# A change to a kernel

A Trainium2 kernel in raw Bass. Each change is traced through the code before it is run; then its result is given, and at the end why.

## The inputs

From the reference program:

~~~python
kernel_name = 'mk_cond_seq_d2_seqx_r8_58cd03'
~~~

The reference program's inputs, by name, type and shape:

~~~text
x: float32 [2, 512, 128]
cond_1024: float32 [2, 128]
L0_cond_ln1_g: float32 [128]
L0_cond_ln1_b: float32 [128]
L0_cond_ln2_g: float32 [128]
L0_cond_ln2_b: float32 [128]
L0_cond_ada_w: float32 [128, 768]
L0_cond_ada_b: float32 [768]
L0_cond_grid_wq: float32 [128, 128]
L0_cond_grid_wk: float32 [128, 128]
L0_cond_grid_wv: float32 [128, 128]
L0_cond_grid_wo: float32 [128, 128]
L0_cond_reg_wq: float32 [128, 128]
L0_cond_reg_wk: float32 [128, 128]
L0_cond_reg_wv: float32 [128, 128]
L0_cond_reg_wo: float32 [128, 128]
L0_cond_ent_wq: float32 [128, 128]
L0_cond_ent_wk: float32 [128, 128]
L0_cond_ent_wv: float32 [128, 128]
L0_cond_ent_wo: float32 [128, 128]
L0_cond_sem_wq: float32 [128, 128]
L0_cond_sem_wk: float32 [128, 128]
L0_cond_sem_wv: float32 [128, 128]
L0_cond_sem_wo: float32 [128, 128]
L0_cond_fus_wg: float32 [512, 4]
L0_cond_fus_bg: float32 [4]
L0_cond_fus_wo: float32 [128, 128]
L0_cond_ffn_w1: float32 [128, 512]
L0_cond_ffn_w2: float32 [512, 128]
L0_cond_ffn_w3: float32 [128, 512]
L1_cond_norm_g: float32 [128]
L1_cond_norm_b: float32 [128]
L1_cond_Wq: float32 [128, 128]
L1_cond_bq: float32 [128]
L1_cond_Wk: float32 [128, 128]
L1_cond_bk: float32 [128]
L1_cond_Wv: float32 [128, 128]
L1_cond_bv: float32 [128]
L1_cond_emb_W: float32 [128, 256]
L1_cond_emb_b: float32 [256]
L1_cond_sn_g: float32 [128]
L1_cond_sn_b: float32 [128]
L1_cond_out_W: float32 [128, 128]
L1_cond_out_b: float32 [128]
~~~

## The kernel

This version passes the check below. Parts that the changes do not touch are left out, as marked.

~~~python
from contextlib import ExitStack
import concourse.bass as bass
from concourse import mybir
F32 = mybir.dt.float32
BF16 = mybir.dt.bfloat16
ALU = mybir.AluOpType
ACT = mybir.ActivationFunctionType
AX = mybir.AxisListType
P = 128
B, S, D = 2, 512, 128
T = B * S
NT = T // P
QT = S // P
H, DH = 16, 8
G = 4
NG = H // G
F = 512
FT = F // P
SCALE = 1.0 / DH ** 0.5
TERMS = 6
DATA = TERMS * DH
MROW = 64
OUTS = 16 * 2 * 3
LOADS = 16 * (2 + 1)
ROWS = MROW + 3 * G
STEPS = 2 * B * NG
VW = 32
WARM = 20
LOOPED = STEPS // 4 - 1
C_GAIN, C_BIAS, C_NG, C_NB, C_BK, C_COND, C_ADA, C_END = 0, 3, 6, 7, 8, 9, 11, 17
A_W, A_GW, A_ID, A_HM, A_LM, A_END = 17, 17 + 768, 17 + 1024, 17 + 1152, 17 + 1280, 17 + 1304
R_G, R_BQ, R_BV, R_OB, R_COND, R_FB, R_END = 0, 256, 384, 512, 640, 896, 900
W_WO, W_FWO, W_FWG, W_W1, W_W3, W_W2, W_QV, W_K, W_OUT, W_END = (
    0, 512, 640, 656, 1168, 1680, 2192, 2448, 2576, 2704)
def program(nc, x, pk_a, pk_b, pk_c, rows, cst_bf, stk_c, stk_o, out):
    ctx = ExitStack()
    with ctx:
        def sb(name, shape, dt=F32):
            return ctx.enter_context(nc.sbuf_tensor(name, shape, dt))
        def sem(name):
            return ctx.enter_context(nc.semaphore(name))
        qk_dram = [[nc.dram_tensor(f"qk_{t}{s}", [B * NG, G, DH, TERMS, S], BF16).ap() for s in "kq"] for t in "gs"]
        x_sb = sb("x_sb", [P, NT, D])
        pa = sb("pa", [P, A_END])
        wb = sb("wb", [P, 1536])
        wc = sb("wc", [P, W_END])
        rw = sb("rw", [P, R_END])
        cb = sb("cb", [P, 2 * P], BF16)
        stk = sb("stk", [ROWS, 4, 2, G, S], BF16)
        nxb = sb("nx", [P, B, S])
        nxs = sb("nxs", [P, B, S])
        vc = sb("vc", [P, 2, B * NG, QT, G * DH])
        vb = sb("vb", [P, 4, QT, G, VW])
        prod = sb("prod", [P, 5 * NT * D])
        parts_mem = sb("parts", [P, 4, 3, B, S], BF16)
        kv = sb("kv", [P, 5, 2, NT, D])
        ql = sb("ql", [P, 2, NT, D])
        o_sb = sb("o_sb", [P, 2, QT, B * NG + 1, G * DH])
        oev = sb("oev", [P, S])
        mneg = sb("mneg", [P, 2, G * QT])
# ... lines 61 to 82 left out
        pv = prod[:, :].rearrange("p (n t d) -> p n t d", n=5, t=NT)
        o_loc = pv[:, 1:4:2]
        woT_sb = oev[:, :].rearrange("p (i c) -> p i c", i=4)
        ident = pa[:, A_ID:A_ID + P]
        hmask = pa[:, A_HM:A_HM + P]
        lmask = pa[:, A_LM:A_LM + 3 * NT]
        ident_b, diag_b = cb[:, 0:P], cb[:, P:2 * P]
        oT_sb = kvf[:, 0:2048].rearrange("p (n i c) -> p n i c", n=QT, i=4)
        xh = kvf[:, 2048:3072].rearrange("p (t d) -> p t d", t=NT)
        nT = kvf[:, 3072:4096].rearrange("p (b s) -> p b s", b=B)
        th = kvf[:, 4096:5120].rearrange("p (n s) -> p n s", n=2)
        hv = kvf[:, 5120:6144].rearrange("p (n s) -> p n s", n=2)
        q_sb = kvf[:, 6144:7168].rearrange("p (t d) -> p t d", t=NT)
        v_sb = kvf[:, 7168:8192].rearrange("p (t d) -> p t d", t=NT)
        ctx_sb = kvf[:, 8192:8448].rearrange("p (b d) -> p b d", b=B)
        kx = kvf[:, 8448:9472].rearrange("p (b s) -> p b s", b=B)
        u_sb = a_buf.rearrange("p n g s -> p (n g s)").rearrange("p (f b s) -> p f b s", f=FT, b=B)
        kt_sb = prod[:, 0:1024].rearrange("p (t d) -> p t d", t=NT)
        qT_sb = prod[:, 1024:2048].rearrange("p (b s) -> p b s", b=B)
        hT = prod[:, 2048:3072].rearrange("p (b s) -> p b s", b=B)
        t4 = prod[:, 3072:4096].rearrange("p (b s) -> p b s", b=B)
        xgb = prod[:, 4096:5120].rearrange("p (t d) -> p t d", t=NT)
        rowmx = ql[:, 0].rearrange("p t d -> p (t d)")
        gate = rowmx[:, 0:32].rearrange("p (k j c) -> p k j c", k=NT // 2, j=2)
        gate_r = rowmx[:, 32:48].rearrange("p (k n j) -> p k n j", k=NT // 2, n=2)
        gate_3 = rowmx[:, 48:80].rearrange("p (k j c) -> p k j c", k=NT // 2, j=2)
        qmx = rowmx[:, 96:224].rearrange("p (b c) -> p b c", b=B)
        qsm = rowmx[:, 224:352].rearrange("p (b c) -> p b c", b=B)
        ksm = rowmx[:, 352:368].rearrange("p (b c) -> p b c", b=B)
        cgb = rowmx[:, 368:624].rearrange("p (b d) -> p b d", b=B)
        cgh = rowmx[:, 624:880].rearrange("p (b d) -> p b d", b=B)
        OUT_BANKS = ((0, 1, 7), (2, 3, 4), (0, 1, 7), (0, 1, 7))
        OW = D + 4
        LAST = ((0, 1, 7), (2, 3, 4))
        ps = ctx.enter_context(nc.psum_tensor("ps", [P, 8, 512], F32))
        def bank(i):
            return ps[:, i, :]
        names = """warm_in warmed x0_in x1_in pa_in wqk_in wb_in wo_in wc_in rw_in cst_in grid0_out sem0_out grid1_out sem1_out kv_moved out_done
          dve_chain act_chain gp_chain tanh_c siluT silb_ready ada_mm gr_mm ga_ready gr_ready var1 rstd1 xh1_ready xT1
          nx_ready nxs_ready qk_mm part1 resid1 part2 part3 tok_mm tok_act ones_set
          primed s_ready s_max split_step m_split mt_ready mt_evac st_ready st_free a_free o_evac ot_ready o_norm o_rec
          loc_scores loc_max loc_soft loc_exp loc_sum loc_inv loc_out
          woT woT_sb fold_mm fold_sb oT oT_sb p_mm logits gate_exp x1_step
          var2 rstd2 xh2_ready xT2 nx2 h_mm h_tanh h_v u_ready y_mm x2_done
          var3 rstd3 xh3_ready xT3 nx3 qv_mm k_mm q_max qv_ready q_exp k_max k_exp kt_mm kt_sb ctx_mm ctx_sb qT qT_sb
          yl_mm var4 rstd4 xh4_ready xT4 h4 h4_tanh u4 z_mm o_ready gb_ready""".split()
        sm = {n: sem(n) for n in names}
        load_done = [sem(f"load_done{u}") for u in range(4)]
        v_done = [sem(f"v_done{u}") for u in range(4)]
        m_done = [sem(f"m_done{u}") for u in range(4)]
        def chainer(eng, s):
            count = [0]
            def link(ins):
                count[0] += 1
                ins.then_inc(s, 1)
                eng.wait_ge(s, count[0])
            return link
        block = ctx.enter_context(nc.Block())
        qk_out = [[sm["grid0_out"], sm["grid1_out"]], [sm["sem0_out"], sm["sem1_out"]]]
        @block.sync
        def _(sp):
# ... lines 144 to 156 left out
            def parts_out(i):
                b, n = i // 4, i % 4
                ty, side = n // 2, n % 2
                dst = qk_dram[ty][side].rearrange("(b g) h d j q -> b (g h d) j q", b=B)[b]
                runs = ((5, 1, 0), (3, 2, 0), (0, 3, 0)) if side else ((0, 3, 0), (3, 2, 1), (5, 1, 2))
                for k, (j0, c, first) in enumerate(runs):
                    sp.wait_ge(sm[f"part{k + 1}"], i + 1)
                    src = parts_mem[:, n, first:first + (c if side else 1), b, :]
                    sp.dma_start(dst[:, j0:j0 + c, :], src if side else src.broadcast_to([P, c, S])) \
                        .then_inc(qk_out[ty][b], 16)
            def load(u, bg):
                for side in range(2):
                    src = qk_dram[u % 2][side].rearrange("n h d j q -> n (d j) h q")
                    sp.dma_start(stk[0:DATA, u, side, :, :], src[bass.ds(bg, 1)].rearrange("o r h q -> (o r) h q")) \
                        .then_inc(load_done[u], 16)
                sp.dma_start(stk[MROW:ROWS, u, 1, :, :].rearrange("r h q -> r (h q)"), stk_o[:, G * S:2 * G * S]) \
                    .then_inc(load_done[u], 16)
            def max_rows(step, u):
                sp.wait_ge(sm["mt_evac"], step + 1)
                sp.dma_start(stk[MROW:ROWS, u, 1, :, :],
                             mrow[:, u % 2, :].unsqueeze(1).broadcast_to([3 * G, G, S])).then_inc(m_done[u], 16)
            def neighbours():
                sp.wait_ge(sm["tok_act"], 3 * NT)
                for slot, to, at, edge, tile_to, tile_at in ((0, 1, 0, 0, 1, 0), (2, 0, 1, P - 1, 0, 1)):
                    far = P - 1 - edge
                    end = (NT - 1) * (edge > 0)
                    for dst, src in ((kv[to:to + P - 1, slot], kv[at:at + P - 1, 1]),
                                     (kv[edge:edge + 1, slot, :, tile_to:tile_to + NT - 1],
                                      kv[far:far + 1, 1, :, tile_at:tile_at + NT - 1]),
                                     (kv[edge:edge + 1, slot, :, end], kv[edge:edge + 1, 1, :, end])):
                        sp.dma_start(dst, src).then_inc(sm["kv_moved"], 16)
            for i in range(3):
                parts_out(i)
# ... lines 190 to 201 left out
            for ty in range(2):
                sp.wait_ge(qk_out[ty][1], OUTS)
            def steps(it, last):
                for u in range(4):
                    n = 4 * it + u
                    if not (last and u == 3):
                        max_rows(n + 1, (u + 1) % 4)
                    if not last:
                        sp.wait_ge(sm["a_free"], 2 + 4 * (n + 1))
                        load(u, 2 * (it + 1) + u // 2)
# ... lines 212 to 220 left out
        def _(gp):
            link = chainer(gp, sm["gp_chain"])
            link(gp.memset(mhalf[:, :], -0.5))
            def inv_std(k, eps, t0, t1, var, ready):
                gp.wait_ge(*var)
                link(gp.tensor_scalar(rstd[:, k, t0:t1], mv[:, k, t0:t1, 1], eps, None, ALU.add))
                gp.tensor_tensor(rstd[:, k, t0:t1], rstd[:, k, t0:t1], mhalf[:, t0:t1], ALU.pow).then_inc(ready, 1)
# ... lines 228 to 234 left out
            def spread_v(u, bg):
                gp.tensor_copy(vb[:, u, :, :, 0:DH].rearrange("p k h (o c) -> p o k h c", o=1),
                               vc[:, u % 2, bass.ds(bg, 1)].rearrange("p o k (h c) -> p o k h c", h=G)).then_inc(v_done[u], 1)
# ... lines 238 to 272 left out
            for a in range(2):
                o8 = o_loc[:, a].rearrange("p t (h d) -> p (t h) d", d=DH)
                ins = gp.tensor_tensor(o8, o8, lsm[:, a, :].unsqueeze(2).broadcast_to([P, NT * H, DH]), ALU.mult)
            ins.then_inc(sm["loc_out"], 1)
            gp.wait_ge(sm["rw_in"], 16)
            cond = rw[:, R_COND:R_COND + 256].rearrange("p (b d) -> p b d", b=B)
# ... lines 279 to 290 left out
        def max_evac(act, step, par):
            act.wait_ge(sm["mt_ready"], step + 1)
            act.activation(mrow[:, par, :], bank(7)[0:3 * G, 0:S // 2].bitcast(BF16), ACT.Copy).then_inc(sm["mt_evac"], 1)
        @block.scalar
        def _(act):
# ... lines 296 to 327 left out
            for j in range(NT, 3 * NT):
                act.wait_ge(sm["tok_mm"], j + 1)
                src = bank(2 + j % 4)
                if j < 2 * NT:
                    dst = kv[:, 1:4:2, :, j - NT, :]
                    act.activation(dst, src.rearrange("p (n a d) -> p n a d", n=2, a=2), ACT.Copy).then_inc(sm["tok_act"], 1)
                else:
                    act.activation(kv[:, 4, :, j - 2 * NT, :], src[:, 0:256].rearrange("p (a d) -> p a d", a=2), ACT.Copy) \
                        .then_inc(sm["tok_act"], 1)
                if j == 15:
                    max_evac(act, 0, 0)
            def o_evac(n):
                act.wait_ge(sm["a_free"], 4 * n + 2)
                act.wait_ge(sm["ot_ready"], n + 1)
                act.activation(oev[:, :], bank(6), ACT.Copy).then_inc(sm["o_evac"], 1)
            def steps(it, last):
                for u in range(4):
                    n = 4 * it + u
                    for kt in range(QT):
                        act.wait_ge(sm["a_free"], 4 * n + kt + 1)
                        for p in range(2):
                            act.wait_ge(sm["st_ready"], 8 * n + 2 * kt + p + 1)
                            act.activation(a_buf[:, kt % 2, 2 * p:2 * p + 2, :], ps[:, 2 + 2 * p:4 + 2 * p, :], ACT.Exp) \
                                .then_inc(sm["st_free"], 1)
                            if kt == 0 and p == 1:
                                o_evac(n)
                            if kt == 2 and p == 0 and not (last and u == 3):
                                max_evac(act, n + 1, (u + 1) % 2)
                        if last and u == 0 and kt == 1:
                            act.wait_ge(sm["loc_soft"], 1)
                            act.activation(ls[:, :], ls[:, :], ACT.Exp).then_inc(sm["loc_exp"], 1)
            def gate_exp(k):
                act.wait_ge(sm["logits"], k + 1)
                act.activation(gate[:, k], gate[:, k], ACT.Exp).then_inc(sm["gate_exp"], 1)
            act.wait_ge(sm["grid1_out"], OUTS)
            act.wait_ge(sm["sem1_out"], OUTS)
# ... lines 364 to 366 left out
            steps(LOOPED, True)
            o_evac(STEPS)
            def nx2(b):
                act.wait_ge(sm["xT2"], b + 1)
                act.activation(nT[:, b, :], bank((5, 0)[b]), ACT.Identity, scale=ga[:, 1, b:b + 1],
                               bias=ba[:, 1, b:b + 1]).then_inc(sm["nx2"], 1)
            def h_tanh(b, f):
                n = FT * b + f
                act.wait_ge(sm["h_mm"], n + 1)
                if n >= 2:
                    act.wait_ge(sm["h_v"], n - 1)
                act.activation(th[:, n % 2], bank(2 + 2 * (n % 2)), ACT.Tanh, scale=0.5).then_inc(sm["h_tanh"], 1)
            def nx3(b):
                act.wait_ge(sm["xT3"], b + 1)
                act.activation(nT[:, b, :], bank(LAST[b][0]), ACT.Identity, scale=pa[:, C_NG:C_NG + 1],
                               bias=pa[:, C_NB:C_NB + 1]).then_inc(sm["nx3"], 1)
            def k_exp(b):
                act.wait_ge(sm["k_max"], b + 1)
                act.activation(kx[:, b, :], bank(LAST[b][2]), ACT.Exp, bias=ksm[:, b, 2:3],
                               accum_out=ksm[:, b, 3:4]).then_inc(sm["k_exp"], 1)
            def q_exp(b):
                act.wait_ge(sm["q_max"], b + 1)
                qb = q_sb[:, QT * b:QT * (b + 1), :]
                act.activation(qb, qb, ACT.Exp).then_inc(sm["q_exp"], 1)
            def k_copy(b):
                act.wait_ge(sm["kt_mm"], b + 1)
                act.activation(kt_sb[:, QT * b:QT * (b + 1), :], bank(LAST[b][2]).rearrange("p (t d) -> p t d", t=QT),
                               ACT.Copy).then_inc(sm["kt_sb"], 1)
            def q_copy(b):
                act.wait_ge(sm["qT"], b + 1)
                act.activation(qT_sb[:, b, :], bank(LAST[b][0]), ACT.Copy).then_inc(sm["qT_sb"], 1)
            def h4(b):
                act.wait_ge(sm["xT4"], b + 1)
                act.activation(hT[:, b, :], bank(LAST[b][0]), ACT.Identity, scale=ga[:, 2, b:b + 1],
                               bias=ba[:, 2, b:b + 1]).then_inc(sm["h4"], 1)
                act.wait_ge(sm["h4"], b + 1)
                act.activation(t4[:, b, :], hT[:, b, :], ACT.Tanh, scale=0.5).then_inc(sm["h4_tanh"], 1)
            def o_copy(t):
                act.wait_ge(sm["oT"], t + 1)
                act.activation(oT_sb[:, t % QT], bank(5 + t % 2).rearrange("p (i c) -> p i c", i=4), ACT.Copy) \
                    .then_inc(sm["oT_sb"], 1)
            for t in range(QT):
                o_copy(t)
            gate_exp(0)
            o_copy(4)
            gate_exp(1)
            for t in range(5, NT):
                o_copy(t)
            gate_exp(2)
            nx2(0)
            h_tanh(0, 0)
            h_tanh(0, 1)
            gate_exp(3)
            h_tanh(0, 2)
            h_tanh(0, 3)
            nx2(1)
            h_tanh(1, 0)
            h_tanh(1, 1)
            nx3(0)
            h_tanh(1, 2)
            k_exp(0)
            q_exp(0)
            h_tanh(1, 3)
            k_copy(0)
            q_copy(0)
            nx3(1)
            k_exp(1)
            q_exp(1)
            h4(0)
            k_copy(1)
            q_copy(1)
            h4(1)
        @block.vector
        def _(dve):
            link = chainer(dve, sm["dve_chain"])
            def stats(k, t, src):
                link(dve.bn_stats(bst[:, t, :], src))
                return dve.bn_aggr(mv[:, k, t, :], bst[:, t, :])
            def normalise(k, t, dst, src):
                return dve.tensor_scalar(dst, src, mv[:, k, t, 0:1], rstd[:, k, t:t + 1], ALU.subtract, ALU.mult)
            dve.memset(parts_mem[:, 0, 0, 0, :], 0.0).then_inc(sm["warm_in"], 1)
            for b in range(B):
# ... lines 449 to 479 left out
            for i in range(9):
                if i < 8:
                    b, n = i // 4, i % 4
                    dve.wait_ge(sm["part1"], i + 1)
                    if i >= 3:
                        dve.wait_ge(sm["part3"], i - 2)
                    dve.scalar_tensor_tensor(resid[i % 3], bank(4 + n), SCALE if n % 2 else 1.0, parts_mem[:, n, 0, b, :],
                                             ALU.mult, ALU.subtract).then_inc(sm["resid1"], 1)
                if i >= 1:
# ... lines 489 to 493 left out
            def row_max(step, r, par):
                dve.wait_ge(sm["s_ready"], 16 * step + r + 1)
                dve.tensor_reduce(mneg[:, par, r:r + 1], bank(r % 2), AX.X, ALU.max, negate=True) \
                    .then_inc(sm["s_max"], 1)
            def split(step, par, k):
                m = mneg[:, par, :].rearrange("p (h q) -> p q h", h=G)
                r = mres[:, par, :].rearrange("p (h q) -> p q h", h=G)
                if k == 0:
                    dve.wait_ge(sm["s_max"], 16 * (step + 1))
                else:
                    dve.wait_ge(sm["split_step"], 4 * step + k)
                if k == 0:
                    dve.tensor_copy(mprt[:, par, :, 0, :], m).then_inc(sm["split_step"], 1)
                elif k == 1:
                    dve.tensor_tensor(r, m, mprt[:, par, :, 0, :], ALU.subtract).then_inc(sm["split_step"], 1)
                elif k == 2:
                    dve.tensor_copy(mprt[:, par, :, 1, :], r).then_inc(sm["split_step"], 1)
                elif k == 3:
                    dve.tensor_tensor(r, r, mprt[:, par, :, 1, :], ALU.subtract).then_inc(sm["split_step"], 1)
                else:
                    dve.tensor_copy(mprt[:, par, :, 2, :], r).then_inc(sm["m_split"], 1)
            def o_inv(n):
                t7 = bank(7).rearrange("p (n c) -> p n c", c=VW)
                dve.wait_ge(sm["ot_ready"], n + 2)
                dve.reciprocal(orec[:, :].unsqueeze(2), t7[:, :, DH:DH + 1]).then_inc(sm["o_rec"], 1)
            def o_norm(n, ty, slot):
                t4d = bank(7).rearrange("p (q h c) -> p q h c", q=QT, c=VW)
                dve.wait_ge(sm["o_rec"], n + 1)
                dst = o_sb[:, ty, :, bass.ds(slot, 1), :].rearrange("p q o (h d) -> p q (o h) d", d=DH)
                inv = orec[:, :].rearrange("p (q h) -> p q h", q=QT).unsqueeze(3).broadcast_to([P, QT, G, DH])
                dve.tensor_tensor(dst, t4d[:, :, :, 0:DH], inv, ALU.mult).then_inc(sm["o_norm"], 1)
            def fold():
                dve.wait_ge(sm["fold_mm"], 1)
                for i, n, bk in ((0, 3, 6), (3, 1, 7)):
                    src = bank(bk)[:, 0:n * (D + 4)].rearrange("p (i c) -> p i c", i=n)
                    for b in range(B):
                        dve.tensor_tensor(wop[:, b, i:i + n, 0:D], src[:, :, 0:D],
                                          gr[:, b:b + 1, 0:D].broadcast_to([P, n, D]), ALU.mult)
                    ins = dve.tensor_copy(wop[:, :, i:i + n, D:D + 4],
                                          src[:, :, D:D + 4].unsqueeze(1).broadcast_to([P, B, n, 4]))
                ins.then_inc(sm["fold_sb"], 1)
                dve.wait_ge(sm["fold_sb"], 1)
                dve.memset(bank(6), 1.0).then_inc(sm["primed"], 1)
            for step in range(2):
                for r in range(4 * G):
                    row_max(step, r, step)
                    if step == 1 and r < 5:
                        split(0, 0, r)
                    if step == 0 and r == 8:
                        fold()
            def steps(it, last):
                for u in range(4):
                    n = 4 * it + u
                    ahead = not (last and u >= 2)
                    for kt in range(QT):
                        for r in range(4 * kt, 4 * kt + 4):
                            if ahead:
                                row_max(n + 2, r, u % 2)
                            if r < 5 and not (last and u == 3):
                                split(n + 1, (u + 1) % 2, r)
                            if r == 4:
                                o_inv(n)
                            if r == 5:
                                o_norm(n, (u + 1) % 2, 2 * it + (u + 1) // 2)
                            if last and (u, r) in ((0, 11), (0, 15), (1, 3), (1, 7)):
                                c = NT * H // 4 * (2 * u + (r % 8 == 7 or r == 15))
                                dve.wait_ge(sm["loc_sum"], 1)
                                dve.reciprocal(lsm[:, :, c:c + NT * H // 4], lsm[:, :, c:c + NT * H // 4]) \
                                    .then_inc(sm["loc_inv"], 1)
            def gate_logits(k):
                g, g3 = gate[:, k], gate_3[:, k]
                b0, _, b3 = OUT_BANKS[k]
                dve.wait_ge(sm["p_mm"], 2 * (k + 1))
                first3 = ps[:, b0:b0 + 2, 0:3 * OW].rearrange("p j (i c) -> p j c i", i=3)
                fourth = bank(b3)[:, 0:2 * OW].rearrange("p (j c) -> p j c", j=2)
                dve.tensor_reduce(g, first3[:, :, D:OW, :], AX.X, ALU.add)
                link(dve.tensor_tensor(g3, fourth[:, :, D:OW], rw[:, R_FB:R_FB + 4].unsqueeze(1).broadcast_to([P, 2, 4]),
                                       ALU.add))
                link(dve.tensor_tensor(g, g, g3, ALU.add))
                link(dve.tensor_reduce(gate_r[:, k, 0], g, AX.X, ALU.max))
                dve.tensor_tensor(g, g, gate_r[:, k, 0].unsqueeze(2).broadcast_to([P, 2, 4]), ALU.subtract) \
                    .then_inc(sm["logits"], 1)
            def x1_pair(k):
                g = gate[:, k]
                dve.wait_ge(sm["gate_exp"], k + 1)
                link(dve.tensor_reduce(gate_r[:, k, 1], g, AX.X, ALU.add))
                link(dve.reciprocal(gate_r[:, k, 1], gate_r[:, k, 1]))
                link(dve.tensor_tensor(g, g, gate_r[:, k, 1].unsqueeze(2).broadcast_to([P, 2, 4]), ALU.mult))
                for m in range(8):
                    j, i = m % 2, m // 2
                    t = 2 * k + j
                    if m >= 2:
                        dve.wait_ge(sm["x1_step"], 8 * k + m - 1)
                    src = bank(OUT_BANKS[k][j])[:, OW * i:OW * i + D] if i < 3 else \
                        bank(OUT_BANKS[k][2])[:, OW * j:OW * j + D]
                    dve.scalar_tensor_tensor(x_sb[:, t, :], src, g[:, j, i:i + 1], x_sb[:, t, :], ALU.mult, ALU.add) \
                        .then_inc(sm["x1_step"], 1)
            def norm_stats(k, b, src, ready):
                for t in range(QT):
                    ins = dve.bn_stats(bst[:, QT * b + t, :], src[:, t, :])
                link(ins)
                for t in range(QT):
                    ins = dve.bn_aggr(mv[:, k, QT * b + t, :], bst[:, QT * b + t, :])
                ins.then_inc(ready, 1)
            def xhat(k, b, src, var, inv, ready):
                dve.wait_ge(inv, b + 1)
                dve.wait_ge(var, b + 1)
                for t in range(QT):
                    normalise(k, QT * b + t, xh[:, QT * b + t, :], src[:, t, :]).then_inc(ready, 1)
            def tiles(b):
                return x_sb[:, QT * b:QT * (b + 1), :]
            def stats2(b):
                dve.wait_ge(sm["x1_step"], 16 * (b + 1))
                norm_stats(1, b, tiles(b), sm["var2"])
            def xh2(b):
                xhat(1, b, tiles(b), sm["var2"], sm["rstd2"], sm["xh2_ready"])
# ... lines 610 to 615 left out
            steps(LOOPED, True)
            o_inv(STEPS)
            o_norm(STEPS, 1, B * NG)
            def ffn(b, f):
                n = FT * b + f
                dve.wait_ge(sm["h_tanh"], n + 1)
                dve.scalar_tensor_tensor(hv[:, n % 2], th[:, n % 2], 1.0, bank(2 + 2 * (n % 2)), ALU.add, ALU.mult) \
                    .then_inc(sm["h_v"], 1)
                dve.wait_ge(sm["h_v"], n + 1)
                dve.tensor_tensor(u_sb[:, f, b, :], hv[:, n % 2], bank(3 + 2 * (n % 2)), ALU.mult).then_inc(sm["u_ready"], 1)
            def x2(b):
                dve.wait_ge(sm["y_mm"], b + 1)
                hb = xh[:, QT * b:QT * (b + 1), :]
                link(dve.tensor_tensor(hb, bank(6).rearrange("p (t d) -> p t d", t=QT),
                                       gr[:, b:b + 1, D:2 * D].broadcast_to([P, QT, D]), ALU.mult))
                dve.tensor_tensor(tiles(b), tiles(b), hb, ALU.add).then_inc(sm["x2_done"], 1)
                dve.wait_ge(sm["x2_done"], b + 1)
                norm_stats(2, b, tiles(b), sm["var3"])
            def xh3(b):
                xhat(2, b, tiles(b), sm["var3"], sm["rstd3"], sm["xh3_ready"])
            def k_max(b):
                k = ksm[:, b, :]
                dve.wait_ge(sm["k_mm"], b + 1)
                link(dve.tensor_reduce(k[:, 0:1], bank(LAST[b][2]), AX.X, ALU.max))
                link(dve.tensor_tensor(k[:, 1:2], k[:, 0:1], pa[:, C_BK:C_BK + 1], ALU.add))
                dve.tensor_tensor(k[:, 2:3], pa[:, C_BK:C_BK + 1], k[:, 1:2], ALU.subtract).then_inc(sm["k_max"], 1)
            def heads(b):
                return q_sb[:, QT * b:QT * (b + 1), :].rearrange("p t (h d) -> p (t h) d", d=DH)
            def q_max(b):
                dve.wait_ge(sm["qv_mm"], b + 1)
                x0 = LAST[b][0]
                qv = ps[:, x0:x0 + 2, :].rearrange("p n (t c) -> p (n t) c", t=2)
                link(dve.tensor_tensor(q_sb[:, QT * b:QT * (b + 1), :], qv[:, :, 0:D],
                                       rw[:, R_BQ:R_BQ + P].unsqueeze(1).broadcast_to([P, QT, D]), ALU.add))
                link(dve.tensor_reduce(qmx[:, b, :], heads(b), AX.X, ALU.max))
                dve.tensor_tensor(heads(b), heads(b), qmx[:, b, :].unsqueeze(2).broadcast_to([P, QT * H, DH]), ALU.subtract) \
                    .then_inc(sm["q_max"], 1)
                dve.tensor_tensor(v_sb[:, QT * b:QT * (b + 1), :], qv[:, :, D:2 * D],
                                  rw[:, R_BV:R_BV + P].unsqueeze(1).broadcast_to([P, QT, D]), ALU.add) \
                    .then_inc(sm["qv_ready"], 1)
            def q_sums(b):
                dve.wait_ge(sm["q_exp"], b + 1)
                link(dve.tensor_reduce(qsm[:, b, :], heads(b), AX.X, ALU.add))
                link(dve.reciprocal(qsm[:, b, :], qsm[:, b, :]))
            def context(b):
                dve.wait_ge(sm["k_exp"], b + 1)
                link(dve.reciprocal(ksm[:, b, 4:5], ksm[:, b, 3:4]))
                dve.wait_ge(sm["ctx_mm"], b + 1)
                dve.scalar_tensor_tensor(ctx_sb[:, b, :], bank(LAST[b][1])[:, 0:D], ksm[:, b, 4:5], hmask, ALU.mult, ALU.mult) \
                    .then_inc(sm["ctx_sb"], 1)
            def stats4(b):
                dve.wait_ge(sm["yl_mm"], b + 1)
                yb = xh[:, QT * b:QT * (b + 1), :]
                link(dve.tensor_tensor(yb.rearrange("p t (h d) -> p (t h) d", d=DH),
                                       bank(LAST[b][2]).rearrange("p (g d) -> p g d", d=DH),
                                       qsm[:, b, :].unsqueeze(2).broadcast_to([P, QT * H, DH]), ALU.mult))
                norm_stats(3, b, yb, sm["var4"])
            def xh4(b):
                xhat(3, b, xh[:, QT * b:QT * (b + 1), :], sm["var4"], sm["rstd4"], sm["xh4_ready"])
            def silu4(b):
                dve.wait_ge(sm["h4_tanh"], b + 1)
                dve.scalar_tensor_tensor(t4[:, b, :], t4[:, b, :], 1.0, hT[:, b, :], ALU.add, ALU.mult) \
                    .then_inc(sm["u4"], 1)
            def result(b):
                dve.wait_ge(sm["z_mm"], b + 1)
                dve.wait_ge(sm["gb_ready"], b + 1)
                hb = xh[:, QT * b:QT * (b + 1), :]
                link(dve.tensor_tensor(hb, bank(LAST[b][1]).rearrange("p (t d) -> p t d", t=QT),
                                       cgh[:, b:b + 1, :].broadcast_to([P, QT, D]), ALU.mult))
                dve.tensor_tensor(tiles(b), hb, xgb[:, QT * b:QT * (b + 1), :], ALU.add).then_inc(sm["o_ready"], 1)
            gate_logits(0)
            gate_logits(1)
            x1_pair(0)
            x1_pair(1)
            stats2(0)
            gate_logits(2)
            xh2(0)
            x1_pair(2)
            ffn(0, 0)
            ffn(0, 1)
            gate_logits(3)
            ffn(0, 2)
            ffn(0, 3)
            x1_pair(3)
            stats2(1)
            xh2(1)
            x2(0)
            ffn(1, 0)
            ffn(1, 1)
            xh3(0)
            ffn(1, 2)
            k_max(0)
            q_max(0)
            ffn(1, 3)
            q_sums(0)
            x2(1)
            context(0)
            xh3(1)
            stats4(0)
            k_max(1)
            xh4(0)
            q_max(1)
            silu4(0)
            q_sums(1)
            result(0)
            context(1)
# ... lines 722 to 725 left out
        def ffn_out(pe, b):
            pe.wait_ge(sm["u_ready"], FT * (b + 1))
            if b > 0:
                pe.wait_ge(sm["x2_done"], b)
            for t in range(QT):
                for f in range(FT):
                    ins = pe.matmul(bank(6)[:, P * t:P * (t + 1)], u_sb[:, f, b, P * t:P * (t + 1)],
                                    wc[:, W_W2 + P * f:W_W2 + P * (f + 1)], start=f == 0, stop=f == FT - 1)
            ins.then_inc(sm["y_mm"], 1)
        @block.tensor
        def _(pe):
            pe.sem_inc(sm["ot_ready"], 1)
# ... lines 738 to 747 left out
            ins.then_inc(sm["ada_mm"], 1)
            def transposes(bk, src, dst, ready, base):
                for t in range(QT):
                    pe.wait_ge(ready, base + t + 1)
                    ins = pe.transpose(bank(bk)[:, P * t:P * (t + 1)], src[:, base + t, :], ident)
                ins.then_inc(dst, 1)
            for b in range(B):
# ... lines 755 to 759 left out
            def qk_product(i):
                b, n = i // 4, i % 4
                pe.wait_ge(sm["nx_ready"], b + 1)
                if i >= 4:
                    pe.wait_ge(sm["resid1"], i - 3)
                pe.matmul(bank(4 + n), wb[:, P * n:P * (n + 1)], nxb[:, b, :], start=True, stop=True).then_inc(sm["qk_mm"], 1)
# ... lines 766 to 784 left out
            def token_unit(k):
                if k < 24:
                    token_product(4 + k // 2, (k % 2,))
                else:
                    token_product(k - 8, (0,))
# ... lines 790 to 798 left out
            def wo_transposes():
                pe.wait_ge(sm["wo_in"], 16)
                for i in range(4):
                    ins = pe.transpose(bank(7)[:, P * i:P * (i + 1)], wc[:, W_WO + P * i:W_WO + P * (i + 1)], ident)
                ins.then_inc(sm["woT"], 1)
            def fold():
                pe.wait_ge(sm["woT_sb"], 1)
                for i in range(4):
                    dst = bank(6 + i // 3)[:, (D + 4) * (i % 3):(D + 4) * (i % 3 + 1)]
                    pe.matmul(dst[:, 0:D], woT_sb[:, i, :], wc[:, W_FWO:W_FWO + D], start=True, stop=True)
                    ins = pe.matmul(dst[:, D:D + 4], woT_sb[:, i, :], wc[:, W_FWG + 4 * i:W_FWG + 4 * (i + 1)],
                                    start=True, stop=True)
                ins.then_inc(sm["fold_mm"], 1)
            def score(u, r, step):
                h, q = r // QT, r % QT
                dst = bank(r % 2)
                if step is not None:
                    pe.wait_ge(sm["s_max"], 16 * step + r - 1)
                ins = pe.matmul(dst, stk[:, u, 1, h, P * q:P * (q + 1)], stk[:, u, 0, h, :], start=True, stop=u % 2 == 1)
                if u % 2 == 0:
                    ins = pe.matmul(dst[:, P * q:P * (q + 1)], ident_b, diag_b, start=False, stop=True)
                ins.then_inc(sm["s_ready"], 1)
            def score_t(u, kt, h, step):
                if h % 2 == 0:
                    pe.wait_ge(sm["st_free"], 8 * step + 2 * kt + h // 2 + 1)
                dst = bank(2 + h)
                ins = pe.matmul(dst, stk[:, u, 0, h, P * kt:P * (kt + 1)], stk[:, u, 1, h, :], start=True, stop=u % 2 == 1)
                if u % 2 == 0:
                    ins = pe.matmul(dst[:, P * kt:P * (kt + 1)], ident_b, diag_b, start=False, stop=True)
                if h % 2 == 1:
                    ins.then_inc(sm["st_ready"], 1)
            def weighted(u, kt, step, half):
                if half == 0:
                    pe.wait_ge(sm["st_free"], 2 + 8 * step + 2 * kt + 2)
                    if kt == 0:
                        pe.wait_ge(sm["o_evac"], step + 1)
                q = slice(S // 2 * half, S // 2 * (half + 1))
                for h in range(G):
                    ins = pe.matmul(bank(6)[VW * h:VW * (h + 1), q], vb[:, u, kt, h, :],
                                    a_buf[:, kt % 2, h, q], start=kt == 0 and half == 0, stop=kt == QT - 1 and half == 1)
                if half == 1:
                    ins.then_inc(sm["a_free"], 1)
            def o_back(n):
                pe.wait_ge(sm["mt_evac"], n + 1)
                pe.wait_ge(sm["o_evac"], n + 1)
                for q in range(QT):
                    ins = pe.transpose(bank(7)[:, P * q:P * (q + 1)], oev[:, P * q:P * (q + 1)], ident)
                ins.then_inc(sm["ot_ready"], 1)
            def max_t(step, par, normed):
                pe.wait_ge(sm["m_split"], step + 1)
                if normed is not None:
                    pe.wait_ge(sm["o_norm"], normed)
                for q in range(QT):
                    ins = pe.transpose(bank(7)[0:3 * G, P // 2 * q:P // 2 * (q + 1)].bitcast(BF16),
                                       mprt[:, par, q].rearrange("p c h -> p (c h)"), ident_b)
                ins.then_inc(sm["mt_ready"], 1)
            pe.wait_ge(sm["cst_in"], 48)
            pe.wait_ge(sm["nxs_ready"], 2)
            pe.wait_ge(sm["gr_ready"], 1)
            for step in range(2):
                pe.wait_ge(load_done[step], LOADS)
                for r in range(4 * G):
                    score(step, r, step if 16 * step + r >= 2 else None)
                    token_unit(16 * step + r)
                    if step == 0 and r == 3:
                        wo_transposes()
                    if step == 0 and r == 7:
                        fold()
                    if step == 1 and r == 8:
                        pe.wait_ge(sm["fold_sb"], 1)
                        max_t(0, 0, None)
            pe.wait_ge(m_done[0], 16)
            pe.wait_ge(sm["tok_act"], 4 * NT)
            for h in range(G):
                score_t(0, 0, h, 0)
            def steps(it, last):
                for u in range(4):
                    n = 4 * it + u
                    ahead = not (last and u >= 2)
                    w = (u + 2) % 4
                    for kt in range(QT):
                        if kt == 0 and ahead:
                            pe.wait_ge(load_done[w], LOADS * (it + 1 + (u >= 2)))
                        more = not (last and u == 3 and kt == 3)
                        if kt == 3 and more:
                            pe.wait_ge(m_done[(u + 1) % 4], 16 * (it + 1 + (u == 3)))
                        def st(h):
                            if more and kt < 3:
                                score_t(u, kt + 1, h, n)
                            elif more:
                                score_t((u + 1) % 4, 0, h, n + 1)
                        def s(i):
                            if ahead:
                                score(w, 4 * kt + i, n + 2)
                        s(0)
                        st(0)
                        st(1)
                        s(1)
                        if kt == 0:
                            pe.wait_ge(v_done[u], it + 1)
                        weighted(u, kt, n, 0)
                        if kt == 1 and not (last and u == 3):
                            max_t(n + 1, (u + 1) % 2, n + 1)
                        s(2)
                        st(2)
                        st(3)
                        s(3)
                        weighted(u, kt, n, 1)
                        if kt == 0:
                            o_back(n)
            with pe.Fori(0, LOOPED) as it:
                steps(it, False)
            steps(LOOPED, True)
            def out_t(t):
                b, q = t // QT, t % QT
                if t == 0:
                    pe.wait_ge(sm["loc_out"], 1)
                elif t == 1:
                    pe.wait_ge(sm["o_evac"], STEPS + 1)
                else:
                    pe.wait_ge(sm["oT_sb"], t - 1)
                if t == QT:
                    pe.wait_ge(sm["o_norm"], STEPS + 1)
                def tile(ty):
                    first = b * NG + 1
                    return o_sb[:, ty, q, first:first + NG, :].rearrange("p g c -> p (g c)")
                srcs = [tile(0), o_loc[:, 0, t, :], o_loc[:, 1, t, :], tile(1)]
                for i, src in enumerate(srcs):
                    ins = pe.transpose(bank(5 + t % 2)[:, P * i:P * (i + 1)], src, ident)
                ins.then_inc(sm["oT"], 1)
            def out_product(t):
                k, j = t // 2, t % 2
                pe.wait_ge(sm["oT_sb"], t + 1)
                if k == 0:
                    pe.wait_ge(sm["s_max"], 16 * STEPS)
                    pe.wait_ge(sm["o_norm"], STEPS + 1)
                elif k >= 2:
                    pe.wait_ge(sm["x1_step"], 8 if k == 2 else 24)
                for i in range(4):
                    bk, c = (OUT_BANKS[k][j], OW * i) if i < 3 else (OUT_BANKS[k][2], OW * j)
                    ins = pe.matmul(bank(bk)[:, c:c + OW], oT_sb[:, t % QT, i, :], wop[:, t // QT, i, :],
                                    start=True, stop=True)
                ins.then_inc(sm["p_mm"], 1)
            def h_products(b, f):
                n = FT * b + f
                pe.wait_ge(sm["nx2"], b + 1)
                if n >= 2:
                    pe.wait_ge(sm["u_ready"], n - 1)
                for k, w in enumerate((W_W1, W_W3)):
                    ins = pe.matmul(bank(2 + 2 * (n % 2) + k), wc[:, w + P * f:w + P * (f + 1)], nT[:, b, :],
                                    start=True, stop=True)
                ins.then_inc(sm["h_mm"], 1)
            def kqv(b):
                x0, x1, x2 = LAST[b]
                pe.wait_ge(sm["nx3"], b + 1)
                pe.wait_ge(sm["nx2"], B)
                pe.matmul(bank(x2), wc[:, W_K:W_K + D], nT[:, b, :], start=True, stop=True).then_inc(sm["k_mm"], 1)
                for t in range(QT):
                    ins = pe.matmul(ps[:, x0 + t // 2, 256 * (t % 2):256 * (t % 2 + 1)], nT[:, b, P * t:P * (t + 1)],
                                    wc[:, W_QV:W_QV + 256], start=True, stop=True)
                ins.then_inc(sm["qv_mm"], 1)
            def k_back(b):
                pe.wait_ge(sm["k_exp"], b + 1)
                for t in range(QT):
                    ins = pe.transpose(bank(LAST[b][2])[:, P * t:P * (t + 1)], kx[:, b, P * t:P * (t + 1)], ident)
                ins.then_inc(sm["kt_mm"], 1)
            def q_back(b):
                pe.wait_ge(sm["q_exp"], b + 1)
                pe.wait_ge(sm["qv_ready"], b + 1)
                for t in range(QT):
                    ins = pe.transpose(bank(LAST[b][0])[:, P * t:P * (t + 1)], q_sb[:, QT * b + t, :], ident)
                ins.then_inc(sm["qT"], 1)
            def context(b):
                pe.wait_ge(sm["kt_sb"], b + 1)
                pe.wait_ge(sm["qv_ready"], b + 1)
                for t in range(QT):
                    ins = pe.matmul(bank(LAST[b][1])[:, 0:D], kt_sb[:, QT * b + t, :], v_sb[:, QT * b + t, :],
                                    start=t == 0, stop=t == QT - 1)
                ins.then_inc(sm["ctx_mm"], 1)
            def linear_out(b):
                pe.wait_ge(sm["ctx_sb"], b + 1)
                pe.wait_ge(sm["qT_sb"], b + 1)
                for t in range(QT):
                    ins = pe.matmul(bank(LAST[b][2])[:, P * t:P * (t + 1)], qT_sb[:, b, P * t:P * (t + 1)], ctx_sb[:, b, :],
                                    start=True, stop=True)
                ins.then_inc(sm["yl_mm"], 1)
            def last_product(b):
                pe.wait_ge(sm["u4"], b + 1)
                for t in range(QT):
                    ins = pe.matmul(bank(LAST[b][1])[:, P * t:P * (t + 1)], t4[:, b, P * t:P * (t + 1)],
                                    wc[:, W_OUT:W_OUT + D], start=True, stop=True)
                ins.then_inc(sm["z_mm"], 1)
            def xT2(b):
                pe.wait_ge(sm["oT_sb"], NT)
                transposes((5, 0)[b], xh, sm["xT2"], sm["xh2_ready"], QT * b)
            def xT3(b):
                transposes(LAST[b][0], xh, sm["xT3"], sm["xh3_ready"], QT * b)
            def xT4(b):
                transposes(LAST[b][0], xh, sm["xT4"], sm["xh4_ready"], QT * b)
            def keep_warm(bk, n):
                for _ in range(n):
                    pe.matmul(bank(bk)[:, 0:2 * P], ident_b, cb[:, :], start=True, stop=True)
            pe.wait_ge(sm["wc_in"], 16)
            out_t(0)
            out_t(1)
            pe.wait_ge(sm["o_norm"], STEPS)
            for q in range(QT):
                ins = pe.transpose(bank(7)[:, P * q:P * (q + 1)], oev[:, P * q:P * (q + 1)], ident)
            ins.then_inc(sm["ot_ready"], 1)
            out_t(2)
            out_product(0)
            out_t(3)
            out_product(1)
            out_product(2)
            out_t(4)
            out_product(3)
            for t in range(5, NT):
                out_t(t)
            out_product(4)
            out_product(5)
            pe.wait_ge(sm["oT_sb"], NT)
            keep_warm(5, 30)
            xT2(0)
            keep_warm(6, 10)
            h_products(0, 0)
            h_products(0, 1)
            out_product(6)
            out_product(7)
            h_products(0, 2)
            h_products(0, 3)
            keep_warm(6, 18)
            ffn_out(pe, 0)
            xT2(1)
            keep_warm(7, 8)
            h_products(1, 0)
            h_products(1, 1)
            keep_warm(7, 18)
            xT3(0)
            h_products(1, 2)
            kqv(0)
            h_products(1, 3)
            k_back(0)
            pe.wait_ge(sm["x2_done"], 1)
            keep_warm(6, 24)
            ffn_out(pe, 1)
            q_back(0)
            keep_warm(5, 16)
            context(0)
            linear_out(0)
            keep_warm(5, 8)
            xT3(1)
            keep_warm(5, 8)
            kqv(1)
            xT4(0)
            keep_warm(5, 16)
            k_back(1)
            q_back(1)
            keep_warm(5, 8)
            last_product(0)
            context(1)
            keep_warm(5, 8)
            linear_out(1)
            keep_warm(5, 32)
            xT4(1)
            keep_warm(5, 18)
            last_product(1)
def _constants():
    import numpy as np
    bf = mybir.dt.np(BF16)
    tok = np.arange(S)
    tile, at = tok // P, tok % P
    kside = np.zeros((MROW - DATA, S), np.float32)
    qside = np.zeros((MROW - DATA, S), np.float32)
    for t in range(QT):
        s = np.sign(tile - t).astype(np.float32)
        kside[3 * t] = -s * P * (tile - t)
        kside[3 * t + 1] = -s * at
        kside[3 * t + 2] = s
        qside[3 * t] = tile == t
        qside[3 * t + 1] = tile == t
        qside[3 * t + 2] = (tile == t) * at
    stk_c = np.zeros((MROW - DATA, 4, 2, G, S), np.float32)
    for u in (0, 2):
# ... lines 1082 to 1096 left out
    return (np.eye(P, dtype=np.float32), hmask, lmask.reshape(P, 3 * NT), cst_bf.astype(bf),
            stk_c.reshape(MROW - DATA, -1).astype(bf), stk_o.reshape(3 * G, -1).astype(bf))
def kernel(**inputs):
# ... lines 1100 to 1106 left out
    def block(w, j):
        return w[..., P * j:P * (j + 1)]
# ... lines 1109 to 1127 left out
    args = [nc.dram_tensor(k, v.shape, mybir.dt.from_np(v.dtype), kind="ExternalInput").ap() for k, v in arrays.items()]
    args.append(nc.dram_tensor("out", (B, S, D), F32, kind="ExternalOutput").ap())
# ... lines 1130 to 1133 left out
~~~

## The check

Each version is built for the chip and then run in the instruction-level simulator with its race detector on. The run must end, and the outputs must be finite and agree with the reference within bounds. A version can fail by a data race, a semaphore race, a deadlock, NaN or inf, wrong values, a read of memory that it has not written, or a refusal by the build. The simulator fills memory that was never written with NaN and refuses most reads of bytes that still belong to an earlier tile.

## Change 1, to the kernel above

~~~diff
--- before.py
+++ after.py
@@ -32,6 +32,7 @@
 R_G, R_BQ, R_BV, R_OB, R_COND, R_FB, R_END = 0, 256, 384, 512, 640, 896, 900
 W_WO, W_FWO, W_FWG, W_W1, W_W3, W_W2, W_QV, W_K, W_OUT, W_END = (
     0, 512, 640, 656, 1168, 1680, 2192, 2448, 2576, 2704)
+T_AT = (6, 8, 11, 14)
 def program(nc, x, pk_a, pk_b, pk_c, rows, cst_bf, stk_c, stk_o, out):
     ctx = ExitStack()
     with ctx:
@@ -111,7 +112,7 @@
         ksm = rowmx[:, 352:368].rearrange("p (b c) -> p b c", b=B)
         cgb = rowmx[:, 368:624].rearrange("p (b d) -> p b d", b=B)
         cgh = rowmx[:, 624:880].rearrange("p (b d) -> p b d", b=B)
-        OUT_BANKS = ((0, 1, 7), (2, 3, 4), (0, 1, 7), (0, 1, 7))
+        OUT_BANKS = ((0, 1, 4), (2, 3, 7), (0, 1, 6), (0, 1, 7))
         OW = D + 4
         LAST = ((0, 1, 7), (2, 3, 4))
         ps = ctx.enter_context(nc.psum_tensor("ps", [P, 8, 512], F32))
@@ -405,18 +406,17 @@
                 act.wait_ge(sm["oT"], t + 1)
                 act.activation(oT_sb[:, t % QT], bank(5 + t % 2).rearrange("p (i c) -> p i c", i=4), ACT.Copy) \
                     .then_inc(sm["oT_sb"], 1)
-            for t in range(QT):
-                o_copy(t)
             gate_exp(0)
             o_copy(4)
+            o_copy(5)
             gate_exp(1)
-            for t in range(5, NT):
-                o_copy(t)
+            o_copy(6)
+            o_copy(7)
             gate_exp(2)
             nx2(0)
             h_tanh(0, 0)
+            gate_exp(3)
             h_tanh(0, 1)
-            gate_exp(3)
             h_tanh(0, 2)
             h_tanh(0, 3)
             nx2(1)
@@ -555,6 +555,11 @@
                                 o_inv(n)
                             if r == 5:
                                 o_norm(n, (u + 1) % 2, 2 * it + (u + 1) // 2)
+                            if last and u == 3 and r in T_AT:
+                                t = T_AT.index(r)
+                                dve.wait_ge(sm["oT"], t + 1)
+                                dve.tensor_copy(oT_sb[:, t], bank(t % 2).rearrange("p (i c) -> p i c", i=4)) \
+                                    .then_inc(sm["oT_sb"], 1)
                             if last and (u, r) in ((0, 11), (0, 15), (1, 3), (1, 7)):
                                 c = NT * H // 4 * (2 * u + (r % 8 == 7 or r == 15))
                                 dve.wait_ge(sm["loc_sum"], 1)
@@ -692,12 +697,12 @@
             xh2(0)
             x1_pair(2)
             ffn(0, 0)
+            gate_logits(3)
             ffn(0, 1)
-            gate_logits(3)
+            x1_pair(3)
+            stats2(1)
             ffn(0, 2)
             ffn(0, 3)
-            x1_pair(3)
-            stats2(1)
             xh2(1)
             x2(0)
             ffn(1, 0)
@@ -871,6 +876,22 @@
             pe.wait_ge(sm["tok_act"], 4 * NT)
             for h in range(G):
                 score_t(0, 0, h, 0)
+            def out_t(t):
+                b, q = t // QT, t % QT
+                if t == 0:
+                    pe.wait_ge(sm["loc_out"], 1)
+                    pe.wait_ge(sm["s_max"], 16 * STEPS)
+                elif t == QT:
+                    pe.wait_ge(sm["o_norm"], STEPS + 1)
+                elif t not in (1, QT + 1):
+                    pe.wait_ge(sm["oT_sb"], t - 1)
+                def tile(ty):
+                    first = b * NG + 1
+                    return o_sb[:, ty, q, first:first + NG, :].rearrange("p g c -> p (g c)")
+                srcs = [tile(0), o_loc[:, 0, t, :], o_loc[:, 1, t, :], tile(1)]
+                for i, src in enumerate(srcs):
+                    ins = pe.transpose(bank(t % 2 + 5 * b)[:, P * i:P * (i + 1)], src, ident)
+                ins.then_inc(sm["oT"], 1)
             def steps(it, last):
                 for u in range(4):
                     n = 4 * it + u
@@ -890,6 +911,8 @@
                         def s(i):
                             if ahead:
                                 score(w, 4 * kt + i, n + 2)
+                            elif u == 3 and 4 * kt + i in T_AT:
+                                out_t(T_AT.index(4 * kt + i))
                         s(0)
                         st(0)
                         st(1)
@@ -909,28 +932,10 @@
             with pe.Fori(0, LOOPED) as it:
                 steps(it, False)
             steps(LOOPED, True)
-            def out_t(t):
-                b, q = t // QT, t % QT
-                if t == 0:
-                    pe.wait_ge(sm["loc_out"], 1)
-                elif t == 1:
-                    pe.wait_ge(sm["o_evac"], STEPS + 1)
-                else:
-                    pe.wait_ge(sm["oT_sb"], t - 1)
-                if t == QT:
-                    pe.wait_ge(sm["o_norm"], STEPS + 1)
-                def tile(ty):
-                    first = b * NG + 1
-                    return o_sb[:, ty, q, first:first + NG, :].rearrange("p g c -> p (g c)")
-                srcs = [tile(0), o_loc[:, 0, t, :], o_loc[:, 1, t, :], tile(1)]
-                for i, src in enumerate(srcs):
-                    ins = pe.transpose(bank(5 + t % 2)[:, P * i:P * (i + 1)], src, ident)
-                ins.then_inc(sm["oT"], 1)
             def out_product(t):
                 k, j = t // 2, t % 2
-                pe.wait_ge(sm["oT_sb"], t + 1)
-                if k == 0:
-                    pe.wait_ge(sm["s_max"], 16 * STEPS)
+                pe.wait_ge(sm["oT_sb"], (QT, QT, NT, NT)[k])
+                if k == 1:
                     pe.wait_ge(sm["o_norm"], STEPS + 1)
                 elif k >= 2:
                     pe.wait_ge(sm["x1_step"], 8 if k == 2 else 24)
@@ -999,31 +1004,26 @@
                 for _ in range(n):
                     pe.matmul(bank(bk)[:, 0:2 * P], ident_b, cb[:, :], start=True, stop=True)
             pe.wait_ge(sm["wc_in"], 16)
-            out_t(0)
-            out_t(1)
+            for t in range(2):
+                out_product(t)
             pe.wait_ge(sm["o_norm"], STEPS)
             for q in range(QT):
                 ins = pe.transpose(bank(7)[:, P * q:P * (q + 1)], oev[:, P * q:P * (q + 1)], ident)
             ins.then_inc(sm["ot_ready"], 1)
-            out_t(2)
-            out_product(0)
-            out_t(3)
-            out_product(1)
-            out_product(2)
-            out_t(4)
-            out_product(3)
-            for t in range(5, NT):
+            for t in range(2, QT):
+                out_product(t)
+            for t in range(QT, NT):
                 out_t(t)
             out_product(4)
             out_product(5)
             pe.wait_ge(sm["oT_sb"], NT)
             keep_warm(5, 30)
             xT2(0)
-            keep_warm(6, 10)
+            keep_warm(7, 10)
             h_products(0, 0)
-            h_products(0, 1)
             out_product(6)
             out_product(7)
+            h_products(0, 1)
             h_products(0, 2)
             h_products(0, 3)
             keep_warm(6, 18)
~~~

### Trace

1. The hunks in order.
- `T_AT = (6, 8, 11, 14)`: a new host tuple.
- `OUT_BANKS`: the fourth-piece bank goes 7→4 for k=0 and 7→6 for k=2. The third bank of k=1 goes 4→7.
- ACT: o_copy(0..3) is removed, o_copy(4..7) is spread between gate_exp calls, and gate_exp(3) moves ahead of h_tanh(0,1).
- DVE `steps`: at last, u=3, r in T_AT, a copy from bank t%2 to `oT_sb[:, t]`, with a wait on oT and an increment of oT_sb.
- DVE tail: gate_logits(3), x1_pair(3) and stats2(1) move earlier.
- PE: `out_t` moves above `steps` with new waits and banks `t % 2 + 5 * b`; `s(i)` calls it in the last step.
- PE: the old `out_t` is deleted, together with its wait `o_evac, STEPS + 1`. `out_product` waits change to oT_sb (4,4,8,8), and o_norm only at k=1.
- PE tail: reordered products, keep_warm(6,10)→(7,10), h_products(0,1) after out_product(7).

2. Where do the out_t calls land? STEPS = 2·2·4 = 16 and LOOPED = 3, so the last step is n=15 (u=3). `ahead` is false only for last and u>=2, so the `elif` fires only for n=15. The calls are t=0 at kt=1 i=2, t=1 at kt=2 i=0, t=2 at kt=2 i=3, and t=3 at kt=3 i=2. The first trips of the Fori never reach them.

3. Are banks 0 and 1 free then? Scores use `bank(r % 2)` for steps 0..15, which is 256 row maxima. `pe.wait_ge(sm["s_max"], 16 * STEPS)` at t=0 waits for all 256, which DVE finishes during n=13. t=2 waits oT_sb>=1 and t=3 waits oT_sb>=2, so each bank is rewritten only after its copy. This closes.

4. Are the sources complete? For b=0 the slots are 1..4. Slot 4 is written by `2 * it + (u + 1) // 2` at it=1,u=3 (ty 0) and at it=2,u=0 (ty 1). `max_t` during n=14 waited o_norm>=15. o_loc is covered by loc_out>=1; its reciprocals are at u=0 and u=1, before DVE reaches r=6 of u=3. Closed by those waits.

5. Could DVE and PE block each other in n=15? DVE at r=4 needs ot_ready>=17, given by o_back(15) at the end of kt=0. At r=6 it needs oT>=1, given by PE at kt=1. PE then needs oT_sb>=1 at kt=2, given by DVE. There is no cycle.

6. Is the DVE copy legal, and are its bytes free? It is fp32 PSUM to fp32 SBUF, [P,4,128] on both sides. oT_sb overlays the kv area, and the first write follows oT>=1, which follows loc_out, as the ACT copy's did. ACT's increments 5..8 follow oT>=5, issued after PE met oT_sb>=4, so the two engines' increments are ordered.

7. Bank 4 for k=0: its last reader is the ACT Exp of n=15, kt=3, p=1. The weighted call at kt=3 waits st_free>=2+120+6+2 = 130. With 2 primed (score_t asks 1 and 2 before any Exp) and 128 Exps, that is all of them. Closed on PE's own queue.

8. Bank 7 for k=1 is first written by the oev transposes and read by DVE's o_inv and o_norm. out_product(2) waits o_norm>=17, so the read is over.

9. What went with the old out_t? The deleted line is `pe.wait_ge(sm["o_evac"], STEPS + 1)`. The tail still reads oev: `pe.transpose(bank(7)[...], oev[:, P * q:P * (q + 1)], ident)`. The writer is ACT's final o_evac(16), `act.activation(oev[:, :], bank(6), ACT.Copy)`, which raises o_evac to 17. Which PE wait now covers it?
- wc_in is a load.
- out_product(0) and (1) wait oT_sb>=4. Those increments come from DVE at r<=14, after out_t(3), which PE issues before weighted(3,3,15,1).
- o_norm>=16 comes from DVE's o_norm(15) at r=5 of n=15.
- Earlier on PE the highest o_evac wait is weighted at step 15 and o_back(15), both 16.

10. ACT's o_evac(16) waits a_free>=66, which is the last weighted increment, so it begins after PE's last `weighted`. Nothing then leads from ACT back to PE. out_product(0) and (1) take array time, but time is not an order. The Trainium skill's overview page says engines run in parallel and synchronise only through semaphores. The write of oev and the transposes' read are therefore unordered.

11. Does the same gap reach bank 6? out_t(5) writes bank 1+5=6 with no wait of its own. out_t(4) waits o_norm>=17, reached through ot_ready>=18, which PE raises itself. ACT's read of bank 6 in o_evac(16) is not in that chain. This is a second unordered pair, and the PSUM page warns that two engines on one bank and quadrant at once collide.

12. Remaining order. k=2 writes bank 6 after oT_sb>=8 and x1_step>=8; k=3 writes bank 7 after x1_step>=24. keep_warm(7,10) follows xT2(0), whose xh2_ready comes after x1_pair(1). h_products(0,1) uses bank 5 after nx2>=1.
ACT's gate_exp(3) needs logits 4, from DVE's gate_logits(3) after ffn(0,0), and PE issues products 6 and 7 before h_products(0,1). No cycle appears.
ACT o_copy(4) overwrites oT_sb slot 0 after oT>=5, which PE raises after the k=0 and k=1 products.

13. Weighing: the reordered pipeline holds for capacity, banks 0, 1, 4 and 7, and progress. The lost wait for o_evac 17 leaves ACT's write of oev against PE's read with no order on any schedule, and bank 6 follows it. The values may even come out right by timing, but the race detector should report the oev pair first. PE, ACT and the out_product waits are printed whole at this point, so no left-out line decides it. The forecast is a data race.

Verdict before the run: it fails with a data race (chance of passing: 4 in 100).

### Result

The version failed with a data race.

~~~text
RaceCondition: Single-core race (core 0)
READ(oev) without proper synchronization with prior op WRITE(oev) which is Activation instruction #214, but this READ is only synchronized with Activation instructions through #213.
Prior Instruction I-822 : ACT Activation wait:S[ot_ready]>=17 out=[dt.float32@oev_set:[[512, 128], [1, 512]]] in=[dt.float32@ps_set+3072:[[4096, 128], [1, 512]], 0, 1, 0] func=ActivationFunctionType.Copy  update:S[o_evac]++1
Current Instruction I-3357 :  PE Matmult wait:S[o_norm]>=16 out=[dt.float32@ps_set+3584:[[4096, 128], [1, 128]]] in=[dt.float32@pa_set+1041:[[1321, 128], [1, 128]], dt.float32@oev_set:[[512, 128], [1, 128]]] start_tensor_calc=True stop_tensor_calc=True is_transpose=True tile_size=(128, 128) tile_position=(0, 0) 
~~~

## Trying a fix

Steps 9 and 10 found it: ACT's `oev` write (#214, waiting `ot_ready` >= 17) against PE's transpose under `o_norm` >= 16, PE being ordered only through #213. Restoring `o_evac` >= `STEPS + 1` before the tail transposes also orders step 11's bank 6 write.

~~~diff
--- before.py
+++ after.py
@@ -1007,4 +1007,5 @@
             for t in range(2):
                 out_product(t)
+            pe.wait_ge(sm["o_evac"], STEPS + 1)
             pe.wait_ge(sm["o_norm"], STEPS)
             for q in range(QT):
~~~

The wait stands before the first tail read of `oev` and before `out_t(5)` writes bank 6, so both pairs close on PE's queue. ACT's last evacuation needs `a_free` 66 and `ot_ready` 17, both raised earlier by PE, so no cycle arises. `out_product(0)` and `out_product(1)` read no `oev` and can stay ahead of it. The remaining risk is a hidden fault in the reordered tail, whose bank and slot reuse appears ordered. Chance of passing: 90 in 100.

The patched version passed the check.

The run confirms that the added wait removes the reported race and that no fault stood hidden behind it in the simulator; the patched version was not run on a chip. The patch cures the fault. It gives up only a start of the tail transposes before ACT's copy, which was the fault itself, and keeps `out_product(0)` and `out_product(1)` ahead. The printed `weighted` calls raise `a_free` 64 times; that PE also raised the first 2 of the forecast's 66 rests on left-out lines.

## Why change 1 failed

The deciding rule, from the Trainium skill's overview page, is that engines run in parallel and synchronize only through semaphores. Before the change, `out_t(1)` stood ahead of the tail transposes on PE's queue and carried the wait for ACT's last copy. On a chip the loss could do harm too: PE could transpose stale or half-written `oev`. Not run.

The trace in hindsight. The forecast was right. Step 9 decided it by listing the PE waits left before the read, and step 10 showed that none leads back to ACT's 17th increment. The result settles the `oev` pair. The second pair, in step 11, is not named by the message: `out_t(5)` writes bank 6 while `o_evac(16)` may read it. By the code the same missing wait leaves it open, and the patched version does not have it, since the added line comes before `out_t(5)`. The passing run agrees with the closures in steps 2 to 8 and 12, for the simulator only.

To carry over. When a helper is moved earlier and its waits rewritten, list each wait it carried and check every access that was ordered behind it, on that engine's queue (here the `oev` transposes and the bank 6 write) or on another engine through a semaphore raised later on that queue. An access that relied on the wait needs some other order in its place.
